# A change to a kernel

A Trainium2 kernel in raw Bass. Each change is traced through the code before it is run; then its result is given, and at the end why.

## The inputs

The reference program's inputs, by name, type and shape:

~~~text
dense_ctx: float32 [1024, 16]
ids: int32 [1024, 39]
tbl_0: float32 [1000, 16]
tbl_1: float32 [125000, 16]
tbl_2: float32 [1000, 16]
tbl_3: float32 [1000, 16]
tbl_4: float32 [1000, 16]
tbl_5: float32 [12500, 16]
tbl_6: float32 [1250, 16]
tbl_7: float32 [1000, 16]
tbl_8: float32 [1000, 16]
tbl_9: float32 [1000, 16]
tbl_10: float32 [1250, 16]
tbl_11: float32 [1000, 16]
tbl_12: float32 [1000, 16]
tbl_13: float32 [1000, 16]
tbl_14: float32 [12500, 16]
tbl_15: float32 [1000, 16]
tbl_16: float32 [125000, 16]
tbl_17: float32 [12500, 16]
tbl_18: float32 [1250, 16]
tbl_19: float32 [1000, 16]
tbl_20: float32 [1250, 16]
tbl_21: float32 [1250, 16]
tbl_22: float32 [12500, 16]
tbl_23: float32 [12500, 16]
tbl_24: float32 [12500, 16]
tbl_25: float32 [12500, 16]
tbl_26: float32 [12500, 16]
tbl_27: float32 [125000, 16]
tbl_28: float32 [1000, 16]
tbl_29: float32 [1000, 16]
tbl_30: float32 [1250, 16]
tbl_31: float32 [12500, 16]
tbl_32: float32 [1250, 16]
tbl_33: float32 [1000, 16]
tbl_34: float32 [12500, 16]
tbl_35: float32 [1000, 16]
tbl_36: float32 [1000, 16]
tbl_37: float32 [12500, 16]
tbl_38: float32 [125000, 16]
W_top1: float32 [400, 512]
b_top1: float32 [512]
W_top2: float32 [512, 256]
b_top2: float32 [256]
W_top3: float32 [256, 1]
L0_rec_W0: float32 [128, 1521]
L0_rec_b0: float32 [128]
L0_rec_W1: float32 [128, 4992]
L0_rec_b1: float32 [128]
L0_rec_W2: float32 [128, 4992]
L0_rec_b2: float32 [128]
~~~

## The kernel

This version passes the check below. Parts that the changes do not touch are left out, as marked.

~~~python
import concourse.bass as bass
from concourse import mybir
from contextlib import ExitStack
B, F, D, H = 1024, 39, 16, 128
BT = 128
T = B // BT
COLS = BT * D
N = 512
Q = COLS // N
JJ, KK = 8, 16
NG = (F + JJ - 1) // JJ
NM = H // KK
ND = 3
NT0 = (F // 2 + 1 + ND - 1) // ND
P0 = ND * F
ROWS = F + ND * NT0 - 1
HALF = 4
RING = 3
SPLIT = 2
CI = 2 * (NG + 1)
ITEMS = Q * CI
L0_ITEMS = 2
LG = (3, 2)
LEAD = L0_ITEMS
FIRST = (-CI, -CI + 1)
FS = F + 1
SB = BT // D
GROUPS = BT // SB
NP = GROUPS // 2
NX = (F * D + 127) // 128
XLAST = F * D - 128 * (NX - 1)
EVERY = 3
TURN = [1 + EVERY * p for p in range(NP)]
CONTRACT = [m + 2 for m in TURN]
# ... lines 35 to 38 left out
TURN_EMB, FIRST_TURN_EMB = TURN[0], 6
WARM = 6
KEEP_X2 = TURN[-1] + 1
M1, M2 = 512, 256
C1, C2 = M1 // 128, M2 // 128
def items_made(t, i, last=False):
    if isinstance(t, int) and t == 0 and i < 0:
        return i - FIRST[0] + 1
    gone = L0_ITEMS if last and i >= ITEMS - CI + L0_ITEMS else 0
    return LEAD + ITEMS * t + i + 1 - gone
def is_l0(i):
    return i % CI < L0_ITEMS
def skipped(i, last):
    return last and i >= ITEMS - CI and is_l0(i)
def slot_free(t, i, slots, last=False):
    if isinstance(t, int) and t == 0 and i < slots:
        return i + 1 if 0 <= i < LEAD else None
    back = i - slots
    while skipped(back, last):
        back -= slots
    return items_made(t, back, last)
def tiles_of(i):
    n = NT0 - HALF if i % CI == 1 else HALF
    return n, n - SPLIT
def l1_item(i):
    return divmod(i % CI - L0_ITEMS, NG)
def build(nc, ids, tables, dense_t, w0a, w0b, b0, w1, w1s, b1, w2, b2, wt1, wt1d, bt1, wt2, bt2, wt3, y_out):
    fp32 = mybir.dt.float32
    fp32r = mybir.dt.float32r
    i32 = mybir.dt.int32
    ALU = mybir.AluOpType
    ACT = mybir.ActivationFunctionType
    AX = mybir.AxisListType
    x0_rows = nc.dram_tensor("x0_rows", [T, ROWS, COLS], fp32)
    x1_rows = nc.dram_tensor("x1_rows", [T, Q, H, N], fp32)
    ctx = ExitStack()
    with ctx:
        def sb(name, shape, dt=fp32):
            return ctx.enter_context(nc.sbuf_tensor(name, shape, dt))
        def pb(name, shape):
            return ctx.enter_context(nc.psum_tensor(name, shape, fp32))
        def sem(name):
            return ctx.enter_context(nc.semaphore(name))
        w0_sb = sb("w0_sb", [P0, NT0 - 2 * SPLIT, H])
        w0_hi = sb("w0_hi", [P0, 2 * SPLIT, H], fp32r)
        w0_lo = sb("w0_lo", [P0, 2 * SPLIT, H], fp32r)
        w1_sb = sb("w1_sb", [128, 2 * NG * (HALF - SPLIT), H])
        w1_hi = sb("w1_hi", [128, 2 * NG * SPLIT, H], fp32r)
        w1_lo = sb("w1_lo", [128, 2 * NG * SPLIT, H], fp32r)
        w2_sb = sb("w2_sb", [H, F, H])
        wt1_sb = sb("wt1_sb", [H, 3, M1])
        wt2_sb = sb("wt2_sb", [128, C1, M2])
        wt3_sb = sb("wt3_sb", [128, C2])
        bias = sb("bias", [128, 4 + C1 + C2])
        eye = sb("eye", [128, 128])
        ids_sb = sb("ids_sb", [BT, F], i32)
        emb = sb("emb", [BT, F, D])
        x0_turned = sb("x0_turned", [128, NX, BT])
        shared = sb("shared", [128, COLS])
        x2 = sb("x2", [H, COLS])
        g_sb = sb("g_sb", [H, FS, BT])
        z1_parts = sb("z1_parts", [H, Q, BT])
        z1 = sb("z1", [H, BT])
        z3 = sb("z3", [H, BT])
        h1 = sb("h1", [128, C1, BT])
        h2 = sb("h2", [128, C2, BT])
        y_sb = sb("y_sb", [1, BT])
        l0_left = sb("l0_left", [P0, N])
        l0_right = sb("l0_right", [P0, NT0, N])
        l1_left = sb("l1_left", [128, NG, N])
        l1_right = sb("l1_right", [128, NM, N])
        x1 = sb("x1", [H, 2, N])
        products = sb("products", [128, RING, HALF, N])
        products_hi = sb("products_hi", [128, 2, SPLIT, N], fp32r)
        products_lo = sb("products_lo", [128, 2, SPLIT, N], fp32r)
        x2_turned = sb("x2_turned", [128, 2, 2, H])
        x0_diag = sb("x0_diag", [128, 2, 2, FS, SB])
        x1_ps = pb("x1_ps", [H, N])
        x2_ps = pb("x2_ps", [H, 2, N])
        turn_ps = pb("turn_ps", [128, N])
        g_ps = pb("g_ps", [128, 2, N])
# ... lines 120 to 122 left out
        mask_made = sem("mask_made")
# ... lines 124 to 135 left out
        l0_loaded = sem("l0_loaded")
        l0_first_loaded = [sem(f"l0_first_loaded{s}") for s in range(2)]
        left_loaded = [sem(f"left_loaded{s}") for s in range(2)]
        w1s_loaded = sem("w1s_loaded")
        right_loaded = [sem(f"right_loaded{s}") for s in range(2)]
        products_made = sem("products_made")
        hi_made = sem("hi_made")
# ... lines 143 to 154 left out
        z3_kept = sem("z3_kept")
        last_x2_turned = sem("last_x2_turned")
        last_x0_turned = sem("last_x0_turned")
        last_x2_kept = sem("last_x2_kept")
        last_diag_made = sem("last_diag_made")
        last_g_made = [sem(f"last_g_made{k}") for k in range(2)]
        last_g_kept = [sem(f"last_g_kept{k}") for k in range(2)]
# ... lines 162 to 166 left out
        y_kept = sem("y_kept")
        y_stored = sem("y_stored")
        x2_banks = (turn_ps[:, :], x1_ps[:, :])
        x0_banks = (x2_ps[:, 0, :], x2_ps[:, 1, :])
        g_by_sample = g_sb[:, :, :].rearrange("k j (b c) -> k c j b", c=GROUPS)
        x0_cols = shared[0:F, :]
        wt1d_sb = shared[64:64 + D, 0:M1]
        dense_sb = shared[64:64 + D, M1:M1 + BT]
        w0a_sb = x2[0:P0, 0:NT0 * H].rearrange("p (t h) -> p t h", t=NT0)
        w0b_sb = x2[0:P0, NT0 * H:2 * NT0 * H].rearrange("p (t h) -> p t h", t=NT0)
        w1s_sb = l1_right[:, :, :].rearrange("p m n -> p (m n)")[:, 0:2 * NG * SPLIT * H].rearrange("p (t h) -> p t h", h=H)
        block = ctx.enter_context(nc.Block())
        @block.sync
        def _(sp):
            def load_l0_first():
                sp.dma_start(l0_left[:, :], bass.AP(x0_rows, 0, [[0, ND], [COLS, F], [1, N]])).then_inc(l0_first_loaded[0], 16)
                for k0, k1 in ((0, HALF), (HALF, NT0)):
                    for delta in range(ND):
                        rows = slice(F * delta, F * (delta + 1))
                        src = x0_rows[0, ND * k0 + delta, 0:N]
                        sp.dma_start(l0_right[rows, k0:k1, :],
                                     bass.AP(x0_rows, src.offset, [[COLS, F], [ND * COLS, k1 - k0], [1, N]])
                                     ).then_inc(l0_first_loaded[k0 // HALF], 16)
            def load_l0(t, q):
                cols = slice(q * N, (q + 1) * N)
                src = x0_rows[bass.ds(t, 1), 0:1, cols]
                sp.dma_start(l0_left[:, :], bass.AP(x0_rows, src.offset, [[0, ND], [COLS, F], [1, N]])).then_inc(l0_loaded, 16)
                for delta in range(ND):
                    rows = slice(F * delta, F * (delta + 1))
                    src = x0_rows[bass.ds(t, 1), delta:delta + 1, cols]
                    sp.dma_start(l0_right[rows, :, :],
                                 bass.AP(x0_rows, src.offset, [[COLS, F], [ND * COLS, NT0], [1, N]])).then_inc(l0_loaded, 16)
            def load_left(t, q, part):
                for g in range(part * LG[0], part * LG[0] + LG[part]):
                    src = x0_rows[bass.ds(t, 1), JJ * g:JJ * g + 1, q * N:(q + 1) * N]
                    sp.dma_start(l1_left[:, g, :], bass.AP(x0_rows, src.offset, [[COLS, JJ], [0, KK], [1, N]])
                                 ).then_inc(left_loaded[part], 16)
            def store_x1(t, q):
                sp.dma_start(x1_rows[bass.ds(t, 1), q, :, :].rearrange("o h n -> h o n"),
                             x1[:, q % 2, :].unsqueeze(1)).then_inc(x1_stored[q % 2], 16)
            def load_right(t, q, half):
                src = x1_rows[bass.ds(t, 1), q, HALF * KK * half:HALF * KK * half + 1, :]
                sp.dma_start(l1_right[:, HALF * half:HALF * (half + 1), :].rearrange("p m n -> p (m n)"),
                             bass.AP(x1_rows, src.offset, [[0, JJ], [HALF * N, KK], [1, HALF * N]])
                             ).then_inc(right_loaded[half], 16)
            def store_x0(t):
                sp.wait_ge(x0_kept, t + 1)
                wrap = ROWS - F
                full, rest = wrap * D // 128, wrap * D % 128
                for rows, g0, ng, at in ((128, 0, NX - 1, 0), (XLAST, NX - 1, 1, 0),
                                         (128, 0, full, F), (rest, full, 1, F)):
                    dst = x0_rows[bass.ds(t, 1), at:at + 1, 0:BT]
                    sp.dma_start(
                        bass.AP(x0_rows, dst.offset + g0 * 128 * BT, [[BT, rows], [128 * BT, ng], [1, BT]]),
                        x0_turned[0:rows, g0:g0 + ng, :],
                    ).then_inc(x0_stored, 16)
            sp.dma_start(ids_sb[:, :], ids[0:BT, :]).then_inc(first_ids_loaded, 16)
            sp.dma_start(w1s_sb, w1s).then_inc(w1s_loaded, 16)
            for dst, src in ((w0a_sb, w0a), (w0b_sb, w0b), (bias[:, 0:1], b0), (bias[:, 1:2], b1),
                             (bias[:, 2:3], b2), (bias[:, 4:4 + C1], bt1), (bias[:, 4 + C1:4 + C1 + C2], bt2),
                             (w1_sb[:, :, :], w1), (w2_sb[:, :, :], w2), (wt1_sb[:, :, :], wt1),
                             (wt1d_sb, wt1d), (wt2_sb[:, :, :], wt2), (wt3_sb[:, :], wt3)):
                sp.dma_start(dst, src).then_inc(weights_loaded, 16)
            store_x0(0)
            sp.wait_ge(x0_stored, 64)
            load_l0_first()
            for part in range(2):
                load_left(0, 0, part)
            sp.wait_ge(products_made, LEAD)
            load_l0(0, 1)
            sp.wait_ge(x1_kept, 1)
            store_x1(0, 0)
            sp.wait_ge(x1_stored[0], 16)
# ... lines 240 to 242 left out
            def tile(t, first=False, last=False):
                for q in range(Q):
                    i = q * CI
                    nt, nq = (t, q + 1) if q + 1 < Q else (t + 1, 0)
                    nnt, nnq = (t, q + 2) if q + 2 < Q else (t + 1, q + 2 - Q)
                    if not (last and q + 2 >= Q):
                        sp.wait_ge(products_made, items_made(t, i + L0_ITEMS - 1))
                        load_l0(nnt, nnq)
                    if not (last and q == Q - 1):
                        sp.wait_ge(x1_kept, Q * t + q + 2)
                        store_x1(nt, nq)
                    if q == 0 and not last:
                        store_x0(t + 1)
                    if q == Q - 1:
                        if last:
                            sp.wait_ge(pair_turned, NP * t)
                        sp.dma_start(x0_cols.unsqueeze(1), x0_rows[bass.ds(t, 1), 0:F, :].rearrange("o f n -> f o n")
                                     ).then_inc(x0_cols_loaded, 16)
                    if not (last and q == Q - 1):
                        sp.wait_ge(hi_made, items_made(t, i + L0_ITEMS + NG - 1))
                        load_right(nt, nq, 0)
                        sp.wait_ge(products_made, items_made(t, i + L0_ITEMS + NG + LG[0] - 1))
                        load_left(nt, nq, 0)
                        sp.wait_ge(products_made, items_made(t, i + CI - 1))
                        load_left(nt, nq, 1)
                        load_right(nt, nq, 1)
                    if q == Q - 1:
                        if not first:
                            sp.wait_ge(y_kept, t)
                            sp.dma_start(y_out[:, bass.ds((t - 1) * BT, BT)], y_sb[:, :]).then_inc(y_stored, 16)
                        sp.dma_start(dense_sb, dense_t[:, bass.ds(t * BT, BT)]).then_inc(dense_loaded, 16)
# ... lines 274 to 281 left out
        def _(pool):
            nc.gpsimd.memset(eye[:, :], 0.0).then_inc(eye_made, 1)
            pool.wait_ge(eye_made, 1)
            nc.gpsimd.affine_select(out=eye[:, :], in_=eye[:, :], compare_op=ALU.not_equal, fill=1.0, base=0,
                                    pattern=[[-1, 128]], channel_multiplier=1).then_inc(eye_made, 1)
            def gather():
                for f in range(F):
                    pool.indirect_dma_start(
                        out=emb[:, f, :], out_offset=None, in_=tables[f],
                        in_offset=bass.IndirectOffsetOnAxis(ap=ids_sb[:, f:f + 1], axis=0),
                    ).then_inc(emb_gathered, 16)
            pool.wait_ge(first_ids_loaded, 16)
            gather()
            with pool.Fori(16, 16 * (T - 1) + 1, 16) as t16:
                pool.wait_ge(emb_turned, t16 // 16)
                pool.dma_start(ids_sb[:, :], ids[bass.ds(t16 * (BT // 16), BT), :]).then_inc(ids_loaded, 16)
                pool.wait_ge(eye_made, 2)
                pool.wait_ge(ids_loaded, t16)
                gather()
        @block.scalar
        def _(act):
            def keep_x0(t):
                act.wait_ge(emb_turned, t + 1)
                if not isinstance(t, int) or t > 0:
                    act.wait_ge(x0_stored, 64 * t)
                nc.scalar.activation(x0_turned[:, 0:NX - 1, :], g_ps[:, 0, :].rearrange("p (g b) -> p g b", b=BT), ACT.Copy)
                nc.scalar.activation(x0_turned[0:XLAST, NX - 1, :], g_ps[0:XLAST, 1, 0:BT], ACT.Copy).then_inc(x0_kept, 1)
            def keep_x1(t, q, used, early=False):
                act.wait_ge(products_used, used)
                if not early:
                    act.wait_ge(x1_stored[q % 2], 16 * (2 * t + q // 2))
                    act.wait_ge(x1_summed, Q * t + q - 1)
                nc.scalar.activation(x1[:, q % 2, :], x1_ps[:, :], ACT.Identity, bias=bias[:, 0:1]).then_inc(x1_kept, 1)
            def keep_x2(t, q, last=False):
                act.wait_ge(products_used, items_made(t, q * CI + CI - 1, last))
                nc.scalar.activation(x2[:, q * N:(q + 1) * N], x2_ps[:, q % 2, :], ACT.Identity,
                                     bias=bias[:, 1:2]).then_inc(x2_kept, 1)
            def place_diag(p, b):
                return nc.scalar.activation(x0_diag[:, p % 2, :, 0:F, b],
                                            turn_ps[:, 2 * H:2 * H + 2 * F].rearrange("p (i j) -> p i j", i=2),
                                            ACT.Copy, scale=x0_diag[:, 0, 0, F, b:b + 1])
            def tail(n, i):
                if i in TURN:
                    p = TURN.index(i)
                    act.wait_ge(pair_turned, NP * n + p + 1)
                    nc.scalar.activation(x2_turned[:, p % 2, :, :], turn_ps[:, 0:2 * H].rearrange("p (i h) -> p i h", i=2),
                                         ACT.Copy)
                    for b in range(SB // 2):
                        place_diag(p, b)
                if i - 1 in TURN:
                    p = TURN.index(i - 1)
                    for b in range(SB // 2, SB):
                        end = place_diag(p, b)
                    end.then_inc(pair_kept, 1)
                if i in CONTRACT:
                    p = CONTRACT.index(i)
                    act.wait_ge(g_made, NP * n + p + 1)
                    nc.scalar.activation(
                        g_by_sample[:, 2 * p:2 * p + 2, :, :],
                        g_ps[:, :, 0:FS * SB].rearrange("k i (j b) -> k i j b", b=SB), ACT.Copy).then_inc(g_kept, 1)
                if i == L2[-1]:
                    act.wait_ge(z3_made, n + 1)
                    nc.scalar.activation(z3[:, :], mlp_ps[:, 0:BT], ACT.Identity, bias=bias[:, 3:4]).then_inc(z3_kept, 1)
                if i == MLP1[-1]:
                    act.wait_ge(h1_made, n + 1)
                    for m in range(C1):
                        end = nc.scalar.activation(h1[:, m, :], mlp_ps[:, m * BT:(m + 1) * BT], ACT.Relu,
                                                   bias=bias[:, 4 + m:5 + m])
                    end.then_inc(h1_kept, 1)
                if i == MLP2:
                    act.wait_ge(h2_made, n + 1)
                    for m in range(C2):
                        end = nc.scalar.activation(h2[:, m, :], mlp_ps[:, m * BT:(m + 1) * BT], ACT.Relu,
                                                   bias=bias[:, 4 + C1 + m:5 + C1 + m])
                    end.then_inc(h2_kept, 1)
                if i == MLP3:
                    act.wait_ge(y_made, n + 1)
                    nc.scalar.activation(y_sb[:, :], mlp_ps[0:1, 0:BT], ACT.Copy).then_inc(y_kept, 1)
                if i == ITEMS - 1:
                    act.wait_ge(y_stored, 16 * (n + 1))
            def split_item(t, i, last=False):
                n, whole = tiles_of(i)
                rows = P0 if is_l0(i) else 128
                act.wait_ge(products_made, items_made(t, i, last))
                free = slot_free(t, i, 2, last)
                if free is not None:
                    act.wait_ge(products_used, free)
                nc.scalar.activation(products_hi[0:rows, i % 2, :, :], products[0:rows, i % RING, whole:n, :],
                                     ACT.Copy).then_inc(hi_made, 1)
            act.wait_ge(b2_scaled, 1)
            act.wait_ge(mask_made, 4)
            act.wait_ge(w0_folded, 3)
            nc.scalar.activation(w0_hi[:, 0:SPLIT, :], w0a_sb[:, HALF - SPLIT:HALF, :], ACT.Copy)
            nc.scalar.activation(w0_hi[:, SPLIT:, :], w0a_sb[:, NT0 - SPLIT:, :], ACT.Copy).then_inc(w_hi_made, 1)
            act.wait_ge(w1s_loaded, 16)
            nc.scalar.activation(w1_hi[:, :, :], w1s_sb, ACT.Copy).then_inc(w_hi_made, 1)
            keep_x0(0)
            for i in FIRST:
# ... lines 380 to 383 left out
            def tile(t, first=False, last=False):
                for i in range(ITEMS):
                    q = i // CI
                    if i % CI == L0_ITEMS + NG - 3 and not (last and q == Q - 1):
                        nt, nq = (t, q + 1) if q + 1 < Q else (t + 1, 0)
                        act.wait_ge(x1_stored[nq % 2], 16 * (2 * nt + nq // 2 + 1))
                    if i + 2 >= ITEMS:
                        if not last:
                            split_item(t + 1, i + 2 - ITEMS)
                    elif not skipped(i + 2, last):
                        split_item(t, i + 2, last)
                    if i % CI == L0_ITEMS - 1 and not skipped(i, last):
                        if q + 1 < Q:
                            if q == 1 and not last:
                                act.wait_ge(x0_stored, 64 * (t + 2))
                            keep_x1(t, q + 1, items_made(t, i, last), early=first and q == 0)
                        else:
                            keep_x1(t + 1, 0, items_made(t, i, last))
                    if i == (FIRST_TURN_EMB if first else TURN_EMB) and not last:
                        keep_x0(t + 1)
                    if not first:
                        tail(t - 1, i)
                    if i == KEEP_X2:
                        keep_x2(t, 0, last)
                    if i % CI == CI - 1 and q > 0:
                        keep_x2(t, q, last)
# ... lines 410 to 413 left out
            def keep_last_g(p):
                act.wait_ge(last_g_made[0], p + 1)
                nc.scalar.activation(g_by_sample[:, 2 * p, :, :], g_ps[:, 0, 0:FS * SB].rearrange("k (j b) -> k j b", b=SB),
                                     ACT.Copy).then_inc(last_g_kept[0], 1)
            for p in range(NP):
                act.wait_ge(last_x2_turned, p + 1)
                if p >= 2:
                    act.wait_ge(last_g_made[1], p - 1)
                nc.scalar.activation(x2_turned[:, p % 2, :, :], x2_banks[p % 2][:, 0:2 * H].rearrange("p (i h) -> p i h", i=2),
                                     ACT.Copy).then_inc(last_x2_kept, 1)
                if p > 0:
                    keep_last_g(p - 1)
# ... lines 426 to 429 left out
        def _(dve):
# ... lines 431 to 434 left out
            nc.vector.tensor_tensor(w0_sb[:, whole:, :], w0a_sb[:, HALF:NT0 - SPLIT, :], w0b_sb[:, HALF:NT0 - SPLIT, :],
                                    ALU.add).then_inc(w0_folded, 1)
            dve.wait_ge(w0_folded, 2)
            nc.vector.tensor_tensor(w0a_sb, w0a_sb, w0b_sb, ALU.add).then_inc(w0_folded, 1)
            nc.vector.tensor_scalar(bias[:, 3:4], bias[:, 2:3], float(D), None, ALU.mult).then_inc(b2_scaled, 1)
            dve.wait_ge(eye_made, 2)
            nc.vector.tensor_reduce(x0_diag[:, 0, 0, F, :], eye[:, :].rearrange("p (d b) -> p b d", b=SB),
                                    AX.X, ALU.add).then_inc(mask_made, 1)
            dve.wait_ge(mask_made, 1)
            for s, i in ((0, 1), (1, 0), (1, 1)):
                nc.vector.tensor_copy(x0_diag[:, s, i, F, :], x0_diag[:, 0, 0, F, :]).then_inc(mask_made, 1)
            dve.wait_ge(mask_made, 4)
            dve.wait_ge(w_hi_made, 1)
            nc.vector.tensor_tensor(w0_lo[:, 0:SPLIT, :], w0a_sb[:, HALF - SPLIT:HALF, :], w0_hi[:, 0:SPLIT, :].bitcast(fp32), ALU.subtract)
            nc.vector.tensor_tensor(w0_lo[:, SPLIT:, :], w0a_sb[:, NT0 - SPLIT:, :], w0_hi[:, SPLIT:, :].bitcast(fp32),
                                    ALU.subtract).then_inc(w_lo_made, 1)
            dve.wait_ge(w_hi_made, 2)
            nc.vector.tensor_tensor(w1_lo[:, :, :], w1s_sb, w1_hi[:, :, :].bitcast(fp32), ALU.subtract).then_inc(w_lo_made, 1)
            def multiply(t, i):
                q, n = i // CI, tiles_of(i)[0]
                slot = i % RING
                if is_l0(i):
# ... lines 457 to 459 left out
                    elif i % CI == 0:
                        dve.wait_ge(l0_loaded, 16 * (1 + ND) * (Q * t + q + 1))
                    left, right = l0_left[:, :], l0_right[:, at:at + n, :]
                    out = products[0:P0, slot, 0:n, :]
                else:
                    half, g = l1_item(i)
                    c = Q * t + q + 1
                    if half == 0 and g == 0:
                        dve.wait_ge(left_loaded[0], 16 * LG[0] * c)
                    if half == 0 and g == LG[0]:
                        dve.wait_ge(left_loaded[1], 16 * LG[1] * c)
                    if g == 0:
                        dve.wait_ge(right_loaded[half], 16 * c)
                    left, right = l1_left[:, g, :], l1_right[:, HALF * half:HALF * (half + 1), :]
                    out = products[:, slot, :, :]
                nc.vector.tensor_tensor(out, left.unsqueeze(1).broadcast_to([left.shape[0], n, N]), right,
                                        ALU.mult).then_inc(products_made, 1)
            def split_item(t, i, last=False):
                n, whole = tiles_of(i)
                rows = P0 if is_l0(i) else 128
                dve.wait_ge(hi_made, items_made(t, i, last))
                nc.vector.tensor_tensor(products_lo[0:rows, i % 2, :, :], products[0:rows, i % RING, whole:n, :],
                                        products_hi[0:rows, i % 2, :, :].bitcast(fp32), ALU.subtract).then_inc(lo_made, 1)
            def sum_x1(t, q):
                dve.wait_ge(x1_kept, Q * t + q + 1)
                if q == 0 and not (isinstance(t, int) and t == 0):
                    dve.wait_ge(z1_made, t)
                nc.vector.tensor_reduce(z1_parts[:, q, :], x1[:, q % 2, :].rearrange("h (d b) -> h b d", b=BT),
                                        AX.X, ALU.add).then_inc(x1_summed, 1)
            def sum_z1(t):
                dve.wait_ge(x1_summed, Q * t + Q)
                if not isinstance(t, int) or t > 0:
                    dve.wait_ge(h1_made, t)
                nc.vector.tensor_reduce(z1[:, :], z1_parts[:, :, :].rearrange("h q b -> h b q"),
                                        AX.X, ALU.add).then_inc(z1_made, 1)
# ... lines 495 to 498 left out
            def tile(t, first=False, last=False):
                for i in range(ITEMS):
                    q, r = i // CI, i % CI
                    if not skipped(i, last):
                        free = slot_free(t, i, RING, last)
                        if free is not None:
                            dve.wait_ge(products_used, free)
                        multiply(t, i)
                        if not skipped(i - 1, last) and not (first and i == 0):
                            split_item(t, i - 1, last)
                    elif i % CI == 0:
                        split_item(t, i - 1)
                    if first and i == 1:
                        sum_x1(0, 0)
                    if q + 1 < Q and r == L0_ITEMS + RING:
                        sum_x1(t, q + 1)
                    if i == SUM_Z1:
                        sum_z1(t)
                    if i == SUM_Z1 + 1 and not last:
                        sum_x1(t + 1, 0)
# ... lines 519 to 523 left out
            def keep_last_g(p):
                dve.wait_ge(last_g_made[1], p + 1)
                nc.vector.tensor_copy(g_by_sample[:, 2 * p + 1, :, :], g_ps[:, 1, 0:FS * SB].rearrange("k (j b) -> k j b", b=SB)
                                      ).then_inc(last_g_kept[1], 1)
            for p in range(NP):
                dve.wait_ge(last_x0_turned, p + 1)
                if p >= 2:
                    dve.wait_ge(last_g_made[1], p - 1)
                for k in range(2):
                    end = nc.vector.tensor_tensor(
                        x0_diag[:, p % 2, k, 0:F, :],
                        x0_banks[p % 2][:, k * F:(k + 1) * F].unsqueeze(2).broadcast_to([128, F, SB]),
                        x0_diag[:, p % 2, k, F, :].unsqueeze(1).broadcast_to([128, F, SB]), ALU.mult)
                end.then_inc(last_diag_made, 1)
                if p > 0:
                    keep_last_g(p - 1)
            keep_last_g(NP - 1)
        @block.tensor
        def _(pe):
            mm = nc.tensor.matmul
            def turn_emb(t):
                pe.wait_ge(emb_gathered, 16 * F * (t + 1))
                flat = emb[:, :, :].rearrange("b f d -> b (f d)")
                for g in range(NX):
                    rows = XLAST if g == NX - 1 else 128
                    last = nc.tensor.transpose(g_ps[0:rows, g // 4, (g % 4) * BT:(g % 4 + 1) * BT],
                                               flat[:, 128 * g:128 * g + rows], eye[:, :])
                last.then_inc(emb_turned, 1)
            def contract(out, w, w_hi, w_lo, at, at_split, rows, i, made, first, last):
                n, whole = tiles_of(i)
                for k in range(whole):
                    mm(out, w[:, at + k, :], products[0:rows, i % RING, k, :], start=first and k == 0, stop=False)
                pe.wait_ge(lo_made, made)
                for k in range(SPLIT):
                    hi = products_hi[0:rows, i % 2, k, :]
                    mm(out, w_hi[:, at_split + k, :], hi, start=False, stop=False)
                    mm(out, w_hi[:, at_split + k, :], products_lo[0:rows, i % 2, k, :], start=False, stop=False)
                    end = mm(out, w_lo[:, at_split + k, :], hi, start=False, stop=last and k == SPLIT - 1)
                end.then_inc(products_used, 1)
# ... lines 563 to 570 left out
            def layer1(t, i, made):
                q = i // CI
                c = Q * t + q
                half, g = l1_item(i)
                pe.wait_ge(products_made, made)
                if g == 0 and half == 0 and not (isinstance(c, int) and c < 2):
                    pe.wait_ge(x2_kept, c - 1)
                at = NG * half + g
                contract(x2_ps[:, q % 2, :], w1_sb, w1_hi, w1_lo, (HALF - SPLIT) * at, SPLIT * at, 128, i, made,
                         at == 0, at == 2 * NG - 1)
            def tail(n, i, last=False):
                if i in TURN:
                    p = TURN.index(i)
                    if p == 0:
                        pe.wait_ge(x2_kept, Q * (n + 1))
                        pe.wait_ge(x0_cols_loaded, 16 * (n + 1))
                    for k in range(2):
                        nc.tensor.transpose(turn_ps[:, k * H:(k + 1) * H], x2[:, 2 * p + k::GROUPS], eye[:, :])
                    for k in range(2):
                        end = nc.tensor.transpose(turn_ps[:, 2 * H + k * F:2 * H + (k + 1) * F],
                                                  x0_cols[:, 2 * p + k::GROUPS], eye[0:F, 0:F])
                    end.then_inc(pair_turned, 1)
                if i in CONTRACT:
                    p = CONTRACT.index(i)
                    pe.wait_ge(pair_kept, NP * n + p + 1)
                    if p > 0:
                        pe.wait_ge(g_kept, NP * n + p)
                    for k in range(2):
                        end = mm(g_ps[:, k, 0:FS * SB], x2_turned[:, p % 2, k, :],
                                 x0_diag[:, p % 2, k, :, :].rearrange("p j b -> p (j b)"), start=True, stop=True)
                    end.then_inc(g_made, 1)
                if i in L2:
                    part = L2.index(i)
                    if part == 0 and not last:
                        pe.wait_ge(g_kept, NP * (n + 1))
                    for j in range(F * part // len(L2), F * (part + 1) // len(L2)):
                        end = mm(mlp_ps[:, 0:BT], w2_sb[:, j, :], g_sb[:, j, :], start=j == 0, stop=j == F - 1)
                    if part == len(L2) - 1:
                        end.then_inc(z3_made, 1)
                if i in MLP1:
                    part = MLP1.index(i)
                    if part == 0:
                        pe.wait_ge(z3_kept, n + 1)
                        pe.wait_ge(z1_made, n + 1)
                        pe.wait_ge(dense_loaded, 16 * (n + 1))
                    for m in range(C1 * part // 2, C1 * (part + 1) // 2):
                        out = mlp_ps[:, m * BT:(m + 1) * BT]
                        cols = slice(128 * m, 128 * (m + 1))
                        for k, z in enumerate((z1[:, :], g_sb[:, F, :], z3[:, :])):
                            mm(out, wt1_sb[:, k, cols], z, start=k == 0, stop=False)
                        end = mm(out, wt1d_sb[:, cols], dense_sb, start=False, stop=True)
                    if part == 1:
                        end.then_inc(h1_made, 1)
                if i == MLP2:
                    pe.wait_ge(h1_kept, n + 1)
                    for m in range(C2):
                        for k in range(C1):
                            end = mm(mlp_ps[:, m * BT:(m + 1) * BT], wt2_sb[:, k, 128 * m:128 * (m + 1)], h1[:, k, :],
                                     start=k == 0, stop=k == C1 - 1)
                    end.then_inc(h2_made, 1)
                if i == MLP3:
                    pe.wait_ge(h2_kept, n + 1)
                    for k in range(C2):
                        end = mm(mlp_ps[0:1, 0:BT], wt3_sb[:, k:k + 1], h2[:, k, :], start=k == 0, stop=k == C2 - 1)
                    end.then_inc(y_made, 1)
                if i == END:
                    pe.wait_ge(y_kept, n + 1)
# ... lines 638 to 645 left out
            def tile(t, first=False, last=False):
                for i in range(ITEMS):
                    if not skipped(i, last):
                        (layer0 if is_l0(i) else layer1)(t, i, items_made(t, i, last))
                    if i == (FIRST_TURN_EMB if first else TURN_EMB) and not last:
                        turn_emb(t + 1)
                    if i == CONTRACT[0] and not (first or last):
                        pe.wait_ge(x0_kept, t + 2)
                    if not first:
                        tail(t - 1, i)
# ... lines 656 to 659 left out
            def contract_last(p):
                pe.wait_ge(last_x2_kept, p + 1)
                pe.wait_ge(last_diag_made, p + 1)
                for k in range(2):
                    if p > 0:
                        pe.wait_ge(last_g_kept[k], p)
                    mm(g_ps[:, k, 0:FS * SB], x2_turned[:, p % 2, k, :],
                       x0_diag[:, p % 2, k, :, :].rearrange("p j b -> p (j b)"), start=True, stop=True).then_inc(last_g_made[k], 1)
            for p in range(NP):
                if p == 0:
                    pe.wait_ge(x0_cols_loaded, 16 * T)
# ... lines 671 to 689 left out
def kernel(**inputs):
# ... lines 691 to 694 left out
    W1 = np.asarray(inputs["L0_rec_W1"]).reshape(H, F, H)
# ... lines 696 to 705 left out
    both = once & np.broadcast_to(delta > 0, k.shape)
    w0a[once] = W0[:, j[once], k[once]].T
    w0b[both] = W0[:, k[both], j[both]].T
    w1 = np.zeros((H, NG * JJ, H), W1.dtype)
    w1[:, :F] = W1
    w1 = w1.reshape(H, NG, JJ, 2, KK, HALF).transpose(2, 4, 3, 1, 5, 0)
    whole = HALF - SPLIT
    arrays = {
        "ids": np.asarray(inputs["ids"]),
        "dense_t": np.asarray(inputs["dense_ctx"]).T,
        "w0a": w0a.reshape(P0, NT0, H),
        "w0b": w0b.reshape(P0, NT0, H),
        "b0": np.asarray(inputs["L0_rec_b0"]).reshape(H, 1),
        "w1": w1[..., :whole, :].reshape(128, -1, H),
        "w1s": w1[..., whole:, :].reshape(128, -1, H),
        "b1": np.asarray(inputs["L0_rec_b1"]).reshape(H, 1),
        "w2": W2.transpose(2, 1, 0),
        "b2": np.asarray(inputs["L0_rec_b2"]).reshape(H, 1),
# ... lines 724 to 734 left out
    for name in arrays:
        arrays[name] = np.ascontiguousarray(arrays[name])
        aps[name] = nc.dram_tensor(f"in_{name}", arrays[name].shape, mybir.dt.from_np(arrays[name].dtype),
                                   kind="ExternalInput").ap()
    y_out = nc.dram_tensor("out_y", (1, B), mybir.dt.float32, kind="ExternalOutput").ap()
# ... lines 740 to 744 left out
~~~

## The check

Each version is built for the chip and then run in the instruction-level simulator with its race detector on. The run must end, and the outputs must be finite and agree with the reference within bounds. A version can fail by a data race, a semaphore race, a deadlock, NaN or inf, wrong values, a read of memory that it has not written, or a refusal by the build. The simulator fills memory that was never written with NaN and refuses most reads of bytes that still belong to an earlier tile.

## Change 1, to the kernel above

~~~diff
--- before.py
+++ after.py
@@ -8,7 +8,8 @@
 N = 512
 Q = COLS // N
 JJ, KK = 8, 16
-NG = (F + JJ - 1) // JJ
+NG = F // JJ
+NW = F - NG * JJ
 NM = H // KK
 ND = 3
 NT0 = (F // 2 + 1 + ND - 1) // ND
@@ -17,10 +18,11 @@
 HALF = 4
 RING = 3
 SPLIT = 2
-CI = 2 * (NG + 1)
+L0_ITEMS = 2
+WIDE = (L0_ITEMS, L0_ITEMS + NG + 1)
+CI = WIDE[1] + NG + 1
 ITEMS = Q * CI
-L0_ITEMS = 2
-LG = (3, 2)
+LG = (2, 2)
 LEAD = L0_ITEMS
 FIRST = (-CI, -CI + 1)
 FS = F + 1
@@ -58,10 +60,13 @@
         back -= slots
     return items_made(t, back, last)
 def tiles_of(i):
-    n = NT0 - HALF if i % CI == 1 else HALF
+    n = {1: NT0 - HALF, WIDE[1]: NW - HALF}.get(i % CI, HALF)
     return n, n - SPLIT
+W1_WHOLE = sum(tiles_of(i)[1] for i in range(L0_ITEMS, CI))
+W1_SPLIT = SPLIT * (CI - L0_ITEMS)
 def l1_item(i):
-    return divmod(i % CI - L0_ITEMS, NG)
+    half, g = divmod(i % CI - L0_ITEMS, NG + 1)
+    return half, g - 1
 def build(nc, ids, tables, dense_t, w0a, w0b, b0, w1, w1s, b1, w2, b2, wt1, wt1d, bt1, wt2, bt2, wt3, y_out):
     fp32 = mybir.dt.float32
     fp32r = mybir.dt.float32r
@@ -82,9 +87,9 @@
         w0_sb = sb("w0_sb", [P0, NT0 - 2 * SPLIT, H])
         w0_hi = sb("w0_hi", [P0, 2 * SPLIT, H], fp32r)
         w0_lo = sb("w0_lo", [P0, 2 * SPLIT, H], fp32r)
-        w1_sb = sb("w1_sb", [128, 2 * NG * (HALF - SPLIT), H])
-        w1_hi = sb("w1_hi", [128, 2 * NG * SPLIT, H], fp32r)
-        w1_lo = sb("w1_lo", [128, 2 * NG * SPLIT, H], fp32r)
+        w1_sb = sb("w1_sb", [128, W1_WHOLE, H])
+        w1_hi = sb("w1_hi", [128, W1_SPLIT, H], fp32r)
+        w1_lo = sb("w1_lo", [128, W1_SPLIT, H], fp32r)
         w2_sb = sb("w2_sb", [H, F, H])
         wt1_sb = sb("wt1_sb", [H, 3, M1])
         wt2_sb = sb("wt2_sb", [128, C1, M2])
@@ -93,26 +98,28 @@
         eye = sb("eye", [128, 128])
         ids_sb = sb("ids_sb", [BT, F], i32)
         emb = sb("emb", [BT, F, D])
-        x0_turned = sb("x0_turned", [128, NX, BT])
+        turned_or_hidden = sb("turned_or_hidden", [128, C1 + C2, BT])
+        x0_turned = turned_or_hidden[:, 0:NX, :]
+        h1 = turned_or_hidden[:, 0:C1, :]
+        h2 = turned_or_hidden[:, C1:, :]
         shared = sb("shared", [128, COLS])
         x2 = sb("x2", [H, COLS])
         g_sb = sb("g_sb", [H, FS, BT])
         z1_parts = sb("z1_parts", [H, Q, BT])
         z1 = sb("z1", [H, BT])
         z3 = sb("z3", [H, BT])
-        h1 = sb("h1", [128, C1, BT])
-        h2 = sb("h2", [128, C2, BT])
         y_sb = sb("y_sb", [1, BT])
         l0_left = sb("l0_left", [P0, N])
         l0_right = sb("l0_right", [P0, NT0, N])
         l1_left = sb("l1_left", [128, NG, N])
+        wide_left = sb("wide_left", [128, HALF, N])
         l1_right = sb("l1_right", [128, NM, N])
         x1 = sb("x1", [H, 2, N])
         products = sb("products", [128, RING, HALF, N])
         products_hi = sb("products_hi", [128, 2, SPLIT, N], fp32r)
         products_lo = sb("products_lo", [128, 2, SPLIT, N], fp32r)
-        x2_turned = sb("x2_turned", [128, 2, 2, H])
-        x0_diag = sb("x0_diag", [128, 2, 2, FS, SB])
+        x2_turned = sb("x2_turned", [128, 2, H])
+        x0_diag = sb("x0_diag", [128, 2, FS, SB])
         x1_ps = pb("x1_ps", [H, N])
         x2_ps = pb("x2_ps", [H, 2, N])
         turn_ps = pb("turn_ps", [128, N])
@@ -136,6 +143,7 @@
         l0_loaded = sem("l0_loaded")
         l0_first_loaded = [sem(f"l0_first_loaded{s}") for s in range(2)]
         left_loaded = [sem(f"left_loaded{s}") for s in range(2)]
+        wide_loaded = [sem(f"wide_loaded{s}") for s in range(2)]
         w1s_loaded = sem("w1s_loaded")
         right_loaded = [sem(f"right_loaded{s}") for s in range(2)]
         products_made = sem("products_made")
@@ -155,6 +163,7 @@
         z3_kept = sem("z3_kept")
         last_x2_turned = sem("last_x2_turned")
         last_x0_turned = sem("last_x0_turned")
+        last_mask_made = sem("last_mask_made")
         last_x2_kept = sem("last_x2_kept")
         last_diag_made = sem("last_diag_made")
         last_g_made = [sem(f"last_g_made{k}") for k in range(2)]
@@ -167,6 +176,9 @@
         y_kept = sem("y_kept")
         y_stored = sem("y_stored")
         x2_banks = (turn_ps[:, :], x1_ps[:, :])
+        done = products[:, 0, :, :].rearrange("p k n -> p (k n)")
+        last_diags = (x0_diag[:, :, :, :], done[:, 0:2 * FS * SB].rearrange("p (i j b) -> p i j b", i=2, j=FS))
+        last_x2s = (x2_turned[:, :, :], done[:, 2 * N:2 * N + 2 * H].rearrange("p (i h) -> p i h", i=2))
         x0_banks = (x2_ps[:, 0, :], x2_ps[:, 1, :])
         g_by_sample = g_sb[:, :, :].rearrange("k j (b c) -> k c j b", c=GROUPS)
         x0_cols = shared[0:F, :]
@@ -174,7 +186,7 @@
         dense_sb = shared[64:64 + D, M1:M1 + BT]
         w0a_sb = x2[0:P0, 0:NT0 * H].rearrange("p (t h) -> p t h", t=NT0)
         w0b_sb = x2[0:P0, NT0 * H:2 * NT0 * H].rearrange("p (t h) -> p t h", t=NT0)
-        w1s_sb = l1_right[:, :, :].rearrange("p m n -> p (m n)")[:, 0:2 * NG * SPLIT * H].rearrange("p (t h) -> p t h", h=H)
+        w1s_sb = l1_right[:, :, :].rearrange("p m n -> p (m n)")[:, 0:W1_SPLIT * H].rearrange("p (t h) -> p t h", h=H)
         block = ctx.enter_context(nc.Block())
         @block.sync
         def _(sp):
@@ -201,6 +213,12 @@
                     src = x0_rows[bass.ds(t, 1), JJ * g:JJ * g + 1, q * N:(q + 1) * N]
                     sp.dma_start(l1_left[:, g, :], bass.AP(x0_rows, src.offset, [[COLS, JJ], [0, KK], [1, N]])
                                  ).then_inc(left_loaded[part], 16)
+            def load_wide(t, q, part):
+                j = NG * JJ + part * HALF
+                n = tiles_of(WIDE[part])[0]
+                src = x0_rows[bass.ds(t, 1), j:j + 1, q * N:(q + 1) * N]
+                sp.dma_start(wide_left[:, 0:n, :], bass.AP(x0_rows, src.offset, [[0, 128], [COLS, n], [1, N]])
+                             ).then_inc(wide_loaded[part], 16)
             def store_x1(t, q):
                 sp.dma_start(x1_rows[bass.ds(t, 1), q, :, :].rearrange("o h n -> h o n"),
                              x1[:, q % 2, :].unsqueeze(1)).then_inc(x1_stored[q % 2], 16)
@@ -230,10 +248,11 @@
             store_x0(0)
             sp.wait_ge(x0_stored, 64)
             load_l0_first()
+            load_wide(0, 0, 0)
+            sp.wait_ge(products_made, LEAD)
+            load_l0(0, 1)
             for part in range(2):
                 load_left(0, 0, part)
-            sp.wait_ge(products_made, LEAD)
-            load_l0(0, 1)
             sp.wait_ge(x1_kept, 1)
             store_x1(0, 0)
             sp.wait_ge(x1_stored[0], 16)
@@ -251,17 +270,21 @@
                     if not (last and q == Q - 1):
                         sp.wait_ge(x1_kept, Q * t + q + 2)
                         store_x1(nt, nq)
-                    if q == 0 and not last:
-                        store_x0(t + 1)
                     if q == Q - 1:
                         if last:
                             sp.wait_ge(pair_turned, NP * t)
                         sp.dma_start(x0_cols.unsqueeze(1), x0_rows[bass.ds(t, 1), 0:F, :].rearrange("o f n -> f o n")
                                      ).then_inc(x0_cols_loaded, 16)
+                    sp.wait_ge(products_made, items_made(t, i + WIDE[0], last))
+                    load_wide(t, q, 1)
+                    if q == 0 and not last:
+                        store_x0(t + 1)
                     if not (last and q == Q - 1):
-                        sp.wait_ge(hi_made, items_made(t, i + L0_ITEMS + NG - 1))
+                        sp.wait_ge(hi_made, items_made(t, i + WIDE[1] - 1))
                         load_right(nt, nq, 0)
-                        sp.wait_ge(products_made, items_made(t, i + L0_ITEMS + NG + LG[0] - 1))
+                        sp.wait_ge(products_made, items_made(t, i + WIDE[1]))
+                        load_wide(nt, nq, 0)
+                        sp.wait_ge(products_made, items_made(t, i + WIDE[1] + LG[0]))
                         load_left(nt, nq, 0)
                         sp.wait_ge(products_made, items_made(t, i + CI - 1))
                         load_left(nt, nq, 1)
@@ -317,14 +340,14 @@
                 nc.scalar.activation(x2[:, q * N:(q + 1) * N], x2_ps[:, q % 2, :], ACT.Identity,
                                      bias=bias[:, 1:2]).then_inc(x2_kept, 1)
             def place_diag(p, b):
-                return nc.scalar.activation(x0_diag[:, p % 2, :, 0:F, b],
+                return nc.scalar.activation(x0_diag[:, :, 0:F, b],
                                             turn_ps[:, 2 * H:2 * H + 2 * F].rearrange("p (i j) -> p i j", i=2),
-                                            ACT.Copy, scale=x0_diag[:, 0, 0, F, b:b + 1])
+                                            ACT.Copy, scale=x0_diag[:, 0, F, b:b + 1])
             def tail(n, i):
                 if i in TURN:
                     p = TURN.index(i)
                     act.wait_ge(pair_turned, NP * n + p + 1)
-                    nc.scalar.activation(x2_turned[:, p % 2, :, :], turn_ps[:, 0:2 * H].rearrange("p (i h) -> p i h", i=2),
+                    nc.scalar.activation(x2_turned[:, :, :], turn_ps[:, 0:2 * H].rearrange("p (i h) -> p i h", i=2),
                                          ACT.Copy)
                     for b in range(SB // 2):
                         place_diag(p, b)
@@ -369,7 +392,7 @@
                 nc.scalar.activation(products_hi[0:rows, i % 2, :, :], products[0:rows, i % RING, whole:n, :],
                                      ACT.Copy).then_inc(hi_made, 1)
             act.wait_ge(b2_scaled, 1)
-            act.wait_ge(mask_made, 4)
+            act.wait_ge(mask_made, 2)
             act.wait_ge(w0_folded, 3)
             nc.scalar.activation(w0_hi[:, 0:SPLIT, :], w0a_sb[:, HALF - SPLIT:HALF, :], ACT.Copy)
             nc.scalar.activation(w0_hi[:, SPLIT:, :], w0a_sb[:, NT0 - SPLIT:, :], ACT.Copy).then_inc(w_hi_made, 1)
@@ -384,7 +407,7 @@
             def tile(t, first=False, last=False):
                 for i in range(ITEMS):
                     q = i // CI
-                    if i % CI == L0_ITEMS + NG - 3 and not (last and q == Q - 1):
+                    if i % CI == WIDE[1] - 3 and not (last and q == Q - 1):
                         nt, nq = (t, q + 1) if q + 1 < Q else (t + 1, 0)
                         act.wait_ge(x1_stored[nq % 2], 16 * (2 * nt + nq // 2 + 1))
                     if i + 2 >= ITEMS:
@@ -419,7 +442,7 @@
                 act.wait_ge(last_x2_turned, p + 1)
                 if p >= 2:
                     act.wait_ge(last_g_made[1], p - 1)
-                nc.scalar.activation(x2_turned[:, p % 2, :, :], x2_banks[p % 2][:, 0:2 * H].rearrange("p (i h) -> p i h", i=2),
+                nc.scalar.activation(last_x2s[p % 2], x2_banks[p % 2][:, 0:2 * H].rearrange("p (i h) -> p i h", i=2),
                                      ACT.Copy).then_inc(last_x2_kept, 1)
                 if p > 0:
                     keep_last_g(p - 1)
@@ -438,12 +461,10 @@
             nc.vector.tensor_tensor(w0a_sb, w0a_sb, w0b_sb, ALU.add).then_inc(w0_folded, 1)
             nc.vector.tensor_scalar(bias[:, 3:4], bias[:, 2:3], float(D), None, ALU.mult).then_inc(b2_scaled, 1)
             dve.wait_ge(eye_made, 2)
-            nc.vector.tensor_reduce(x0_diag[:, 0, 0, F, :], eye[:, :].rearrange("p (d b) -> p b d", b=SB),
+            nc.vector.tensor_reduce(x0_diag[:, 0, F, :], eye[:, :].rearrange("p (d b) -> p b d", b=SB),
                                     AX.X, ALU.add).then_inc(mask_made, 1)
             dve.wait_ge(mask_made, 1)
-            for s, i in ((0, 1), (1, 0), (1, 1)):
-                nc.vector.tensor_copy(x0_diag[:, s, i, F, :], x0_diag[:, 0, 0, F, :]).then_inc(mask_made, 1)
-            dve.wait_ge(mask_made, 4)
+            nc.vector.tensor_copy(x0_diag[:, 1, F, :], x0_diag[:, 0, F, :]).then_inc(mask_made, 1)
             dve.wait_ge(w_hi_made, 1)
             nc.vector.tensor_tensor(w0_lo[:, 0:SPLIT, :], w0a_sb[:, HALF - SPLIT:HALF, :], w0_hi[:, 0:SPLIT, :].bitcast(fp32), ALU.subtract)
             nc.vector.tensor_tensor(w0_lo[:, SPLIT:, :], w0a_sb[:, NT0 - SPLIT:, :], w0_hi[:, SPLIT:, :].bitcast(fp32),
@@ -464,14 +485,18 @@
                 else:
                     half, g = l1_item(i)
                     c = Q * t + q + 1
-                    if half == 0 and g == 0:
-                        dve.wait_ge(left_loaded[0], 16 * LG[0] * c)
-                    if half == 0 and g == LG[0]:
-                        dve.wait_ge(left_loaded[1], 16 * LG[1] * c)
-                    if g == 0:
-                        dve.wait_ge(right_loaded[half], 16 * c)
-                    left, right = l1_left[:, g, :], l1_right[:, HALF * half:HALF * (half + 1), :]
-                    out = products[:, slot, :, :]
+                    if g < 0:
+                        dve.wait_ge(wide_loaded[half], 16 * c)
+                        left, right = x1[:, q % 2, :], wide_left[:, 0:n, :]
+                    else:
+                        if half == 0 and g == 0:
+                            dve.wait_ge(left_loaded[0], 16 * LG[0] * c)
+                        if half == 0 and g == LG[0]:
+                            dve.wait_ge(left_loaded[1], 16 * LG[1] * c)
+                        if g == 0:
+                            dve.wait_ge(right_loaded[half], 16 * c)
+                        left, right = l1_left[:, g, :], l1_right[:, HALF * half:HALF * (half + 1), :]
+                    out = products[:, slot, 0:n, :]
                 nc.vector.tensor_tensor(out, left.unsqueeze(1).broadcast_to([left.shape[0], n, N]), right,
                                         ALU.mult).then_inc(products_made, 1)
             def split_item(t, i, last=False):
@@ -525,15 +550,19 @@
                 dve.wait_ge(last_g_made[1], p + 1)
                 nc.vector.tensor_copy(g_by_sample[:, 2 * p + 1, :, :], g_ps[:, 1, 0:FS * SB].rearrange("k (j b) -> k j b", b=SB)
                                       ).then_inc(last_g_kept[1], 1)
+            dve.wait_ge(last_x0_turned, 1)
+            for k in range(2):
+                nc.vector.tensor_copy(last_diags[1][:, k, F, :], x0_diag[:, k, F, :]).then_inc(last_mask_made, 1)
+            dve.wait_ge(last_mask_made, 2)
             for p in range(NP):
                 dve.wait_ge(last_x0_turned, p + 1)
                 if p >= 2:
                     dve.wait_ge(last_g_made[1], p - 1)
                 for k in range(2):
                     end = nc.vector.tensor_tensor(
-                        x0_diag[:, p % 2, k, 0:F, :],
+                        last_diags[p % 2][:, k, 0:F, :],
                         x0_banks[p % 2][:, k * F:(k + 1) * F].unsqueeze(2).broadcast_to([128, F, SB]),
-                        x0_diag[:, p % 2, k, F, :].unsqueeze(1).broadcast_to([128, F, SB]), ALU.mult)
+                        last_diags[p % 2][:, k, F, :].unsqueeze(1).broadcast_to([128, F, SB]), ALU.mult)
                 end.then_inc(last_diag_made, 1)
                 if p > 0:
                     keep_last_g(p - 1)
@@ -571,13 +600,13 @@
             def layer1(t, i, made):
                 q = i // CI
                 c = Q * t + q
-                half, g = l1_item(i)
                 pe.wait_ge(products_made, made)
-                if g == 0 and half == 0 and not (isinstance(c, int) and c < 2):
+                if i % CI == L0_ITEMS and not (isinstance(c, int) and c < 2):
                     pe.wait_ge(x2_kept, c - 1)
-                at = NG * half + g
-                contract(x2_ps[:, q % 2, :], w1_sb, w1_hi, w1_lo, (HALF - SPLIT) * at, SPLIT * at, 128, i, made,
-                         at == 0, at == 2 * NG - 1)
+                at = i % CI - L0_ITEMS
+                whole = sum(tiles_of(n)[1] for n in range(L0_ITEMS, i % CI))
+                contract(x2_ps[:, q % 2, :], w1_sb, w1_hi, w1_lo, whole, SPLIT * at, 128, i, made,
+                         i % CI == L0_ITEMS, i % CI == CI - 1)
             def tail(n, i, last=False):
                 if i in TURN:
                     p = TURN.index(i)
@@ -596,8 +625,8 @@
                     if p > 0:
                         pe.wait_ge(g_kept, NP * n + p)
                     for k in range(2):
-                        end = mm(g_ps[:, k, 0:FS * SB], x2_turned[:, p % 2, k, :],
-                                 x0_diag[:, p % 2, k, :, :].rearrange("p j b -> p (j b)"), start=True, stop=True)
+                        end = mm(g_ps[:, k, 0:FS * SB], x2_turned[:, k, :],
+                                 x0_diag[:, k, :, :].rearrange("p j b -> p (j b)"), start=True, stop=True)
                     end.then_inc(g_made, 1)
                 if i in L2:
                     part = L2.index(i)
@@ -663,8 +692,8 @@
                 for k in range(2):
                     if p > 0:
                         pe.wait_ge(last_g_kept[k], p)
-                    mm(g_ps[:, k, 0:FS * SB], x2_turned[:, p % 2, k, :],
-                       x0_diag[:, p % 2, k, :, :].rearrange("p j b -> p (j b)"), start=True, stop=True).then_inc(last_g_made[k], 1)
+                    mm(g_ps[:, k, 0:FS * SB], last_x2s[p % 2][:, k, :],
+                       last_diags[p % 2][:, k, :, :].rearrange("p j b -> p (j b)"), start=True, stop=True).then_inc(last_g_made[k], 1)
             for p in range(NP):
                 if p == 0:
                     pe.wait_ge(x0_cols_loaded, 16 * T)
@@ -706,18 +735,26 @@
     both = once & np.broadcast_to(delta > 0, k.shape)
     w0a[once] = W0[:, j[once], k[once]].T
     w0b[both] = W0[:, k[both], j[both]].T
-    w1 = np.zeros((H, NG * JJ, H), W1.dtype)
-    w1[:, :F] = W1
-    w1 = w1.reshape(H, NG, JJ, 2, KK, HALF).transpose(2, 4, 3, 1, 5, 0)
-    whole = HALF - SPLIT
+    w1, w1s = [], []
+    for i in range(L0_ITEMS, CI):
+        half, g = l1_item(i)
+        n, whole = tiles_of(i)
+        if g < 0:
+            j = NG * JJ + half * HALF
+            tiles = W1[:, j:j + n, :].transpose(2, 1, 0)
+        else:
+            tiles = W1[:, JJ * g:JJ * (g + 1), HALF * KK * half:HALF * KK * (half + 1)]
+            tiles = tiles.reshape(H, JJ, KK, HALF).transpose(1, 2, 3, 0).reshape(128, HALF, H)
+        w1.append(tiles[:, :whole])
+        w1s.append(tiles[:, whole:])
     arrays = {
         "ids": np.asarray(inputs["ids"]),
         "dense_t": np.asarray(inputs["dense_ctx"]).T,
         "w0a": w0a.reshape(P0, NT0, H),
         "w0b": w0b.reshape(P0, NT0, H),
         "b0": np.asarray(inputs["L0_rec_b0"]).reshape(H, 1),
-        "w1": w1[..., :whole, :].reshape(128, -1, H),
-        "w1s": w1[..., whole:, :].reshape(128, -1, H),
+        "w1": np.concatenate(w1, axis=1),
+        "w1s": np.concatenate(w1s, axis=1),
         "b1": np.asarray(inputs["L0_rec_b1"]).reshape(H, 1),
         "w2": W2.transpose(2, 1, 0),
         "b2": np.asarray(inputs["L0_rec_b2"]).reshape(H, 1),
~~~

### Trace

**Step 1. Hunks in order.**
- Constants: `NG`, new `NW`, `WIDE`, `CI`, `LG`.
- `tiles_of`, `W1_WHOLE`, `W1_SPLIT`, `l1_item`: item shapes.
- `w1_sb/hi/lo` sizes.
- `x0_turned`, `h1`, `h2` become views of `turned_or_hidden`.
- `l1_left` shrinks, `wide_left` is new, `x2_turned` and `x0_diag` lose their second buffer.
- Semaphores `wide_loaded`, `last_mask_made`.
- - `done`, `last_diags[1]`, `last_x2s[1]`: views of `products` slot 0.
- `w1s_sb` length.
- SP: `load_wide`; reordered prologue; `store_x0` moved; new waits.
- ACT: `place_diag`, `tail`, `mask_made` 2, the x1_stored position, `last_x2s`.
- DVE: fewer mask copies, the wide branch of `multiply`, the mask copy at the end.
- PE: `layer1` offsets, operands in `tail` and `contract_last`.
- Host: weight packing.

**Step 2. Constants.** F=39 gives NG=4 and NW=7. `WIDE=(2,7)`, CI=7+4+1=12, the same as the old 2·6. Q=4, ITEMS=48. A block is: 0,1 layer 0; 2 wide (4 tiles); 3..6 g=0..3 of half 0; 7 wide (3 tiles); 8..11 g=0..3 of half 1. `l1_item(7)`: divmod(5,5)=(1,0), so (1,-1). `l1_item(2)`=(0,-1). Item 7 has n=3, whole=1; item 1 still has 3. W1_WHOLE=9·2+1=19, W1_SPLIT=20. Both match the loops.

**Step 3. Space, bytes per partition.** Added: `wide_left` 8192. Saved: hidden/turned 5632−3072=2560, `w1_sb` 512, `l1_left` 2048, `x2_turned` 1024, `x0_diag` 2560; in all 8704. The net is −512, so a kernel that fitted still fits. `w1s_sb` takes 20·128=2560 of 4096 elements of `l1_right`.

**Step 4. Do the weights and products agree?** `W1[:, j:j+n, :].transpose(2,1,0)` is (k, j, h). The wide product has x1's row k on partition k times x0 row j broadcast by `[[0, 128], [COLS, n], [1, N]]`. Rows are 32..35 for part 0 and 36..38 for part 1. Narrow: partition 16·j+kk, tile m holds W1 column 64·half+4·kk+m; `load_right` steps `HALF * N` over KK and takes 4 rows, which agrees. In `layer1`, item 7 has whole=10, item 8 has 11, item 11 has 17 with two tiles, ending at 19; the split offset ends at 18+2=20. `start` falls on item 2 and `stop` on item 11. Item 7 reads products tile 0 whole and 1..2 split, all written by `out = products[:, slot, 0:n, :]`.

**Step 5. Is x1 kept before item 2 reads it?** The wide branch waits only on `wide_loaded`. For block 0 of tile 0, `if first and i == 1: sum_x1(0, 0)` makes DVE wait `x1_kept` 1 before item 2. For q+1, `sum_x1(t, q + 1)` at r=5 of block q waits it. For the next tile `sum_x1(t + 1, 0)` at `SUM_Z1 + 1` does so inside tile t (the value is unseen, but the call sits in the loop). DVE program order then covers the read.

**Step 6. Can ACT overwrite x1 while a wide item reads it?** `keep_x1(t, q+1)` writes the slot of q−1 and waits `products_used` for item 12q+1. PE waits `products_made` for that item, and DVE made it after item 12(q−1)+7. For tile t+1, q=1, the old reader is item 43 of tile t, and the wait is on item 1 of t+1. The early call writes slot 1, not yet used. No overlap remains.

**Step 7. `wide_left` shared by two parts.** Part 1 is loaded after `items_made(t, i + WIDE[0], last)`; for t=0, q=0 this is 2+2+1=5, the count after item 2. In the last tile at i=36 item 38 loses 2, so 2+48t+37, which equals the actual count since 36 and 37 are skipped. Part 0 of the next block waits for item 7. DVE waits 16·c on the semaphore of its half, each with one DMA in flight. The Trainium skill's DMA page says only the full 16 means that all data landed; every wait asks for full multiples.

**Step 8. Other loads.** `load_left` part 0 (g=0,1) waits for item 9, the last reader of g=1; part 1 for item 11. `hi_made` of item 6 follows ACT's `x1_stored` wait at r=4, which precedes `split_item(6)`, so `load_right` sees stored x1 rows. DVE thresholds are 32·c, matching two DMAs per part.

**Step 9. Does moving `store_x0` break order or hang?** SP now issues it after item 2 is made; item 2 needs `wide_loaded[0]` and x1, neither of which needs this store. In tile 0 SP blocks until `x0_kept` 2 at ACT item 6, with `load_wide(0,0,1)` already issued, so DVE, ACT and PE reach item 6. ACT's wait for 64·(t+2) at item 13 comes later. Reading x0_rows[t+1] starts at q=2 (`load_l0`); SP has by then waited `x1_kept` Qt+3 at q=1, and that keep follows ACT's `x0_stored` wait. `load_wide(t+1,0,0)` is later still. In the prologue, moving `load_left` behind `products_made` 2 is harmless, since the two first items need only `l0_first_loaded`.

**Step 10. `turned_or_hidden`.** x0_turned is planes 0..4, h1 0..3, h2 4..5. Can h1 be written while the store DMA reads? ACT waits `x0_stored` at item 13; the h1 write needs `z3_kept`, which needs L2, which waits the last `g_kept`, issued by ACT at item 24. So the write follows. Can `keep_x0` overwrite h1 or h2 before PE has read them? ACT waits `y_made` at MLP3 in the preceding tile; PE matmuls complete in program order, per the TensorE page of the Trainium skill. The last tile writes no x0_turned. Ordered both ways.

**Step 11. Single `x2_turned` and `x0_diag`.** Pair p is placed at items 1+3p and 2+3p and contracted at 3+3p, where ACT waits `g_made` for p. The next write is ACT's at 4+3p, so it is after the wait. For p=7 the next tile follows the same wait.

**Step 12. Masks.** The reduce and one copy give `mask_made`=2, which ACT awaits. The removed DVE wait on its own copy is covered: ACT waits 2 before `w_hi_made`, which DVE waits. Row F is never overwritten by `0:F` writes.

**Step 13. Slot 0 of `products` at the end.** Its last item is 45. Diag 1 uses columns 0..639, x2 1024..1279, disjoint. DVE waits `last_x0_turned` 1, incremented by PE after the last tile; PE had waited `lo_made` of 45, which follows `hi_made`, so all three readers are done. ACT's first write to `last_x2s[1]` waits `last_x2_turned` 2, also after PE's items. The mask copies are awaited by `last_mask_made` 2 before being read. From p=2 reuse waits `last_g_made[1]` p−1. PE waits both kept semaphores.

**Step 14. Unseen lines.** `layer0`, the item lists and the prologue loops are left out; nothing printed conflicts with them.

**Step 15. Weighing.** No fault was found. The riskiest new access is DVE's read of x1 in the wide items, closed by the wait in `sum_x1` and by `act.wait_ge(products_used, used)`. The overlay of x0_turned on h1 is next, closed by the waits on `x0_stored` and `y_made`. The version is expected to pass.

Verdict before the run: it passes the check (chance of passing: 88 in 100).

### Result

The version passed the check.

## Why change 1 passed

A near version deadlocked:

~~~text
DeadlockException: Deadlock detected!
simulate(): machine quiescent with 42 timeline(s) still parked — deadlock:
  core 0 I-104: parked on SemWait { wait: SyncWait { sync_type: semaphore, id: 111, ant_name: Some("x0_kept"), wait_mode: sem_ge_imm, wait_value: Some(2), wait_reg: None }, receive_overhead_ns: 0 }
  core 0 I-1893: parked on SemWait { wait: SyncWait { sync_type: semaphore, id: 121, ant_name: Some("wide_loaded1"), wait_mode: sem_ge_imm, wait_value: Some(16), wait_reg: None }, receive_overhead_ns: 7 }
[cut]
~~~

From that version to this one:

~~~diff
--- before.py
+++ after.py
@@ -271,6 +271,4 @@
                         sp.wait_ge(x1_kept, Q * t + q + 2)
                         store_x1(nt, nq)
-                    if q == 0 and not last:
-                        store_x0(t + 1)
                     if q == Q - 1:
                         if last:
@@ -280,4 +278,6 @@
                     sp.wait_ge(products_made, items_made(t, i + WIDE[0], last))
                     load_wide(t, q, 1)
+                    if q == 0 and not last:
+                        store_x0(t + 1)
                     if not (last and q == Q - 1):
                         sp.wait_ge(hi_made, items_made(t, i + WIDE[1] - 1))
~~~

The easiest place to break is SP's queue in tile 0. `store_x0(1)` begins with `sp.wait_ge(x0_kept, t + 1)`, value 2, and everything SP issues after it is held until then.

ACT raises `x0_kept` to 2 in `keep_x0(t + 1)` at item `FIRST_TURN_EMB`, 6. ACT runs two items ahead. At item 5 its `split_item` waits for product 7 (`products_made` 10), and at item 6, before `keep_x0`, for product 8 (11). Product 7 is the second wide item, which DVE starts only after `dve.wait_ge(wide_loaded[half], 16 * c)`.

The near version put `store_x0(t + 1)` before `load_wide(t, q, 1)`. SP waited for ACT, ACT for DVE's product 7, and DVE for a load queued behind SP's wait. The message prints two ends of that ring: I-104 parked on `x0_kept` 2 and I-1893 on `wide_loaded1` 16. ACT's park is in the cut part, so that link is read from the code.

Here `load_wide(t, q, 1)` comes first. Its own wait needs only product 2 (`products_made` 5), so products 7 and 8 can be made and ACT reaches `keep_x0(1)`. The deciding rule, a wait holding everything later on its queue, comes from the code and the message. Later tiles call `keep_x0` at item 1, before ACT needs product 7, so the old order should not close this ring there (not run).

On a chip. No chip run of this version is shown, and a pass in the simulator leaves that open.

The trace in hindsight. The forecast was right. Step 9 decided it: it noted `load_wide(0,0,1)` already issued when SP blocks for `x0_kept` 2. It did not spell out that ACT's two-item lookahead needs products 7 and 8 first, which makes the order essential.



Steps 5 and 13 leaned on left-out lines: the value of `SUM_Z1`, and PE's order of `last_x2_turned` after its items. Step 9's claim that the first two items need only `l0_first_loaded` rests on left-out lines of `multiply`. The pass settles these for the simulated run.

To carry over. When a load is added to a queue that also carries a blocking store, trace what the store's wait needs, counting the other engine's lookahead, and check that no needed load is queued behind that wait.
